# A change to a kernel

A Trainium2 kernel in raw Bass. Each change is traced through the code before it is run; then its result is given, and at the end why.

## The inputs

From the reference program:

~~~python
kernel_name = 'mk_xattn_ffn_d1_seqx_r2_6a9774'
~~~

The reference program's inputs, by name, type and shape:

~~~text
x: float32 [8, 512, 2048]
ctx_4096: float32 [8, 512, 2048]
L0_ffn_gate: float32 [8, 16]
L0_ffn_kernel: float32 [2048, 2048]
L0_ffn_bias: float32 [2048]
L0_ffn_lora_A: float32 [16, 32, 2048]
L0_ffn_lora_B: float32 [16, 2048, 32]
L0_ffn_lora_A_shared: float32 [32, 2048]
L0_ffn_lora_B_shared: float32 [2048, 32]
~~~

## The kernel

This version passes the check below. Parts that the changes do not touch are left out, as marked.

~~~python
from contextlib import ExitStack
import concourse.bass as bass
import numpy as np
from concourse import mybir
FP32 = mybir.dt.float32
FP16 = mybir.dt.float16
F32R = mybir.dt.float32r
U32 = mybir.dt.uint32
ALU = mybir.AluOpType
ACT = mybir.ActivationFunctionType
AXX = mybir.AxisListType.X
P = 128
B, L, D = 8, 512, 2048
TT = L // P
GC = 512
GPB = D // GC
NG = B * GPB
CT = GC // P
HALF = L // 2
TOPK = int(2 * np.log(L))
NT = B * TT
KT = D // P
# ... lines 23 to 27 left out
TSCALE = 2.0 ** 10
QSCALE = 2.0 ** 9
HSCALE = 1024.0
AXSCALE = 2.0 ** -21
ER, EI, OR, OI = range(4)
TURN = (2, 3, 0, 1)
# ... lines 34 to 37 left out
    even = 2 * np.pi * n * f / HALF
    odd = 2 * np.pi * n * (2 * f + 1) / L
# ... lines 40 to 51 left out
        return np.ascontiguousarray(a.reshape(2, P, 4, P).transpose(1, 0, 2, 3), dtype=dt)
# ... lines 53 to 55 left out
def ahead(b, g, k):
    c = (g + k) // GPB
    return (b + c if c else b), (g + k) % GPB
def piece(b, g, h):
    return 2 * GPB * b + 2 * g + h - GPB * B
def later(b, i):
    return not (isinstance(b, int) and b == 0 and i == 0)
def build(nc, x, ctx, gateT, w, bias, lora_a, lora_bT, lora_as, lora_bsT, fwd_tab, inv_tab, eye, rank_sel, nyq_mask, fwd_pair, out):
# ... lines 64 to 73 left out
    with ExitStack() as outer:
# ... lines 75 to 89 left out
        ps = outer.enter_context(nc.psum_tensor("ps", [P, 8, 512], FP32))
# ... lines 91 to 94 left out
        nyq = sb("nyq", [P, 1], FP32, mid)
# ... lines 96 to 113 left out
        with ExitStack() as st:
# ... lines 115 to 152 left out
            with nc.Block() as block:
# ... lines 154 to 203 left out
                def _(pe):
# ... lines 205 to 216 left out
                    for i in range(8):
                        if i >= 4:
                            pe.wait_ge(s_bt_out, i - 3)
                        for k in range(NLT):
                            last = nc.tensor.matmul(ps[:, 4 + i % 4, :],
# ... lines 222 to 226 left out
                def _(dve):
# ... lines 228 to 239 left out
                    for t in range(2 * TT):
                        dve.wait_ge(s_xs[t % TT], 16 * (t // TT + 1))
                        for c in range(TT):
                            last = nc.vector.bn_stats(bn[:, t, 6 * c:6 * c + 6], xs[:, t % TT, c * 512:(c + 1) * 512])
                        last.then_inc(s_xs_used, 1)
                    dve.wait_ge(s_xs_used, 2 * TT)
                    for t in range(2 * TT):
                        last = nc.vector.bn_aggr(mv[:, t, :], bn[:, t, :])
# ... lines 248 to 273 left out
        with ExitStack() as st:
# ... lines 275 to 282 left out
            spe = sb("spe", [P, 2, 2, 3, GC], FP32, st)
            spo = sb("spo", [P, 2, 2, 2, GC], FP32, st)
            mr = sb("mr", [P, 4, GC], FP32, st)
            mi = sb("mi", [P, 4, GC], FP32, st)
            mhr = sb("mhr", [P, 2, GC], FP32, st)
            mhi = sb("mhi", [P, 2, GC], FP32, st)
            cp = sb("cp", [P, 4, GC], FP32, st)
            op = sb("op", [P, 2, 4, GC], FP32, st)
            eo = sb("eo", [P, CT, L], FP32, st)
            cr = sb("cr", [P, CT, L], FP32, st)
            wd = sb("wd", [P, CT, L], FP32, st)
# ... lines 294 to 300 left out
            wsum = sb("wsum", [P, KT], FP32, st)
            wtop = sb("wtop", [P, 4], FP32, st)
# ... lines 303 to 315 left out
            s_wst = sem("s_wst", st)
# ... lines 317 to 334 left out
            cprod = sem("cprod", st)
            cp_sum = sem("cp_sum", st)
            cp_turn = sem("cp_turn", st)
            corr_spec = sem("corr_spec", st)
            corr_out = sem("corr_out", st)
# ... lines 340 to 345 left out
            exp_ok = sem("exp_ok", st)
# ... lines 347 to 351 left out
            w_spec = sem("w_spec", st)
            oprod = sem("oprod", st)
            pair_sum = sem("pair_sum", st)
            op_sum = sem("op_sum", st)
            hi_sum = sem("hi_sum", st)
# ... lines 357 to 362 left out
            wx_used = sem("wx_used", st)
            top_ok = sem("top_ok", st)
            topall_ok = sem("topall_ok", st)
            scale_ok = sem("scale_ok", st)
            wch_ok = sem("wch_ok", st)
            wcl_ok = sem("wcl_ok", st)
            with nc.Block() as block:
                @block.sync
                def _(sp):
# ... lines 372 to 383 left out
                    def load_weights(b, g, h):
                        sp.dma_start(wc[:, :], w_b[b - B // 2, g, :, h * (D // 2):(h + 1) * (D // 2)]).then_inc(s_wc, 16)
                    def store_weights(b, g, h):
                        m = piece(b, g, h)
                        sp.wait_ge(wch_ok, m + 1)
                        sp.wait_ge(wcl_ok, m + 1)
                        half_cols = slice(h * (D // 2), (h + 1) * (D // 2))
                        sp.dma_start(w_pair_b[0, b - B // 2, g, :, half_cols], wch[:, :]).then_inc(s_wst, 16)
                        sp.dma_start(w_pair_b[1, b - B // 2, g, :, half_cols], wcl).then_inc(s_wst, 16)
                    def step(b, g, more, lead, far, last, rows, convert):
                        n = GPB * b + g
                        if far:
                            load_row(*ahead(b, g, 3))
                            load_query(*ahead(b, g, 3))
                        if not convert:
                            sp.wait_ge(row_used, n + 1)
                            sp.dma_start(xrow[:, :], w_t[n]).then_inc(s_wx, 16)
                        elif rows:
                            sp.wait_ge(row_used, n + 1)
                            nb, nt = ahead(b, g, 1)
                            sp.dma_start(xrow[:, :], x_g[nb + 2, :, nt, :]).then_inc(s_xrow, 16)
                        if convert:
                            store_weights(b, g, 0)
                            sp.wait_ge(s_wst, 32 * piece(b, g, 0) + 32)
                            load_weights(b, g, 1)
                        if not last:
                            load_context(*ahead(b, g, 4))
                        if not convert:
# ... lines 412 to 427 stand in the diff
                    sp.wait_ge(a_spec, 4)
                    load_ctx(sp, 0, 2)
# ... lines 430 to 435 left out
                    with sp.Fori(1, B // 2) as b:
                        for g in range(GPB):
                            step(b, g, True, True, True, False, True, False)
                    load_weights(B // 2, 0, 0)
# ... lines 440 to 450 left out
                def _(pool):
# ... lines 452 to 458 left out
                    def rest_of_u(b, g):
                        m, k = GPB * b + g, g % 2
                        for i, h in enumerate((1, 0)):
                            pool.wait_ge(u_hi, 2 * m + i + 1)
                            nc.gpsimd.tensor_tensor(cgl[:, k, 2 * h:2 * h + 2, :], cg[:, k, 2 * h:2 * h + 2, :], uh[:, 2 * h:2 * h + 2, :],
                                                    ALU.subtract).then_inc(u_lo, 1)
                    def fold_q(b, g):
                        m, k = GPB * b + g, g % 2
                        if later(b, g):
                            pool.wait_ge(q_lo, 2 * m)
                        pool.wait_ge(q_norm, 4 * m + 4)
                        nc.gpsimd.tensor_tensor(qa[:, :, :], xg[:, k, 0:2, :], xg[:, k, 2:4, :], ALU.add).then_inc(q_fold, 1)
                        nc.gpsimd.tensor_tensor(xg[:, k, 0:2, :], xg[:, k, 0:2, :], xg[:, k, 2:4, :], ALU.subtract).then_inc(q_fold, 1)
                    def rest_of_q(b, g):
                        m, k = GPB * b + g, g % 2
                        pool.wait_ge(q_fold, 2 * m + 2)
                        for h, src in enumerate((qa[:, :, :], xg[:, k, 0:2, :])):
                            pool.wait_ge(q_hi, 2 * m + h + 1)
                            nc.gpsimd.tensor_tensor(ql[k][:, 2 * h:2 * h + 2, :], src, qh[:, 2 * h:2 * h + 2, :], ALU.subtract).then_inc(q_lo, 1)
                    def corr_sums(b, g):
                        m = GPB * b + g
# ... lines 480 to 501 stand in the diff
                                nc.gpsimd.tensor_tensor(op[:, 1, i, :], mhi[:, 0, :], mhi[:, 1, :], ALU.subtract).then_inc(op_sum, 1)
                    def next_rows(b):
# ... lines 504 to 507 left out
                        nc.gpsimd.tensor_tensor(nbn[:, :], nm1[:, :], rsn[:, :], ALU.mult).then_inc(rsn_ok, 1)
                    def step(b, g, more, lead, far, rows):
                        if more:
                            fold_q(*ahead(b, g, 2))
                        if lead:
                            corr_sums(*ahead(b, g, 1))
                        out_sums(b, g)
                        if far:
                            subtract_row(*ahead(b, g, 3))
                        if rows and g == GPB - 1:
                            next_rows(b)
                        if more:
                            rest_of_q(*ahead(b, g, 2))
                        if far:
                            rest_of_u(*ahead(b, g, 3))
# ... lines 523 to 549 left out
                def _(act):
                    def normalise(b, g):
# ... lines 552 to 559 left out
                        for t in range(TT):
                            nc.scalar.activation(xg[:, k, t, :], xg[:, k, t, :], ACT.Identity,
                                                 bias=nbb[:, t:t + 1], scale=rsb[:, t:t + 1]).then_inc(q_norm, 1)
                    def high_of_q(b, g):
                        m, k = GPB * b + g, g % 2
                        if later(b, g):
                            act.wait_ge(q_spec, 4 * m)
                        for h, src in enumerate((qa[:, :, :], xg[:, k, 0:2, :])):
                            act.wait_ge(q_fold, 2 * m + h + 1)
                            nc.scalar.activation(qh[:, 2 * h:2 * h + 2, :], src, ACT.Copy).then_inc(q_hi, 1)
                    def high_of_u(b, g):
                        m, k = GPB * b + g, g % 2
                        if later(b, g):
                            act.wait_ge(a_spec, 4 * m)
                        for i, h in enumerate((1, 0)):
                            act.wait_ge(u_sub, 2 * m + i + 1)
                            nc.scalar.activation(uh[:, 2 * h:2 * h + 2, :], cg[:, k, 2 * h:2 * h + 2, :], ACT.Copy).then_inc(u_hi, 1)
                    def turn_row(b, g):
                        m = GPB * b + g
                        act.wait_ge(cp_sum, 2 * m + 2)
                        nc.scalar.activation(cp[0:1, EI, :], cp[0:1, EI, :], ACT.Copy, scale=-1.0).then_inc(cp_turn, 1)
# ... lines 581 to 602 stand in the diff
                        nc.scalar.activation(nmax[:, :], m16[:, :, 0], ACT.Copy, scale=-1.0 / (QSCALE * TSCALE)).then_inc(nmax_ok, 1)
                        act.wait_ge(nmax_ok, m + 1)
                        for j in range(CT):
                            nc.scalar.activation(ps[:, j, :], cr[:, j, :], ACT.Exp, bias=nmax[:, j:j + 1],
                                                 scale=1.0 / (QSCALE * TSCALE)).then_inc(exp_ok, 1)
                    def sums_of_top(b, g):
                        m = GPB * b + g
                        act.wait_ge(top12_ok, m + 1)
                        for j in range(CT):
                            nc.scalar.activation(m12[:, j, :], m16[:, j, 0:TOPK], ACT.Exp, bias=nmax[:, j:j + 1],
                                                 scale=1.0 / (QSCALE * TSCALE), accum_out=zsum[:, j:j + 1]).then_inc(z_ok, 1)
                    def divide_w(b, g):
                        m = GPB * b + g
                        act.wait_ge(rz_ok, m + 1)
                        for j in range(CT):
                            act.wait_ge(exp_ok, 4 * m + j + 1)
                            nc.scalar.activation(ps[:, j, :], ps[:, j, :], ACT.Copy, scale=rz[:, j:j + 1]).then_inc(w_scaled, 1)
                    def transposed_out(b, g):
                        n = GPB * b + g
                        if later(b, g):
                            act.wait_ge(w_spec, 8 * n)
                        for k in range(4):
                            act.wait_ge(wt_spec, 4 * n + k + 1)
                            nc.scalar.activation(wt[:, 0, k, :], ps[:, k, :], ACT.Copy, scale=WSCALE).then_inc(wt_hi, 1)
                    def weights_high(b, g, h):
                        m = piece(b, g, h)
                        if not (isinstance(m, int) and m == 0):
                            act.wait_ge(s_wst, 32 * m)
                        act.wait_ge(s_wc, 16 * m + 16)
                        nc.scalar.activation(wch[:, :], wc[:, :], ACT.Copy, scale=w_scale[:, 0:1]).then_inc(wch_ok, 1)
                    def sum_of_weights(b, g):
                        n = GPB * b + g
                        act.wait_ge(s_wx, 16 * n + 16)
                        nc.scalar.activation(xrow[:, :], xrow[:, :], ACT.Abs, accum_out=wsum[:, bass.ds(n, 1)]).then_inc(wx_used, 1)
                    def row_statistics(b, g):
                        n = GPB * b + g
                        if g == 0 and later(b, g):
                            act.wait_ge(rsn_ok, 2 * b)
                        act.wait_ge(s_xrow, 16 * n + 16)
                        nc.scalar.activation(xrow[:, :], xrow[:, :], ACT.Copy, accum_out=rsum[:, g:g + 1]).then_inc(row_sum, 1)
                        act.wait_ge(row_sum, n + 1)
                        nc.scalar.activation(nm1[:, g:g + 1], rsum[:, g:g + 1], ACT.Copy, scale=-1.0 / D).then_inc(row_mean, 1)
                        act.wait_ge(row_mean, n + 1)
                        nc.scalar.activation(xrow[:, :], xrow[:, :], ACT.Square, bias=nm1[:, g:g + 1], accum_out=ssq[:, g:g + 1]).then_inc(row_used, 1)
                        if g == GPB - 1:
# ... lines 648 to 654 stand in the diff
                        if more:
                            high_of_q(*ahead(b, g, 2))
                        if rows:
                            row_statistics(b, g)
                        if lead:
                            turn_row(*ahead(b, g, 1))
                        if far:
# ... lines 662 to 680 stand in the diff
                    nc.scalar.activation(fth[:, :, :, :], ft[:, :, :, :], ACT.Copy).then_inc(tab_hi, 1)
                    nc.scalar.activation(fnh[:, :, :, :], ft[:, :, OR:OI + 1, :], ACT.Copy, scale=-1.0).then_inc(tab_hi, 1)
                    act.wait_ge(tab_lo, 1)
                    nc.scalar.activation(fnl[:, :, :, :], ftl[:, :, OR:OI + 1, :], ACT.Copy, scale=-1.0).then_inc(tab_hi, 1)
# ... lines 685 to 698 left out
                    exponentials(0, 0)
                    sums_of_top(0, 0)
                    divide_w(0, 0)
                    for g in range(GPB):
                        step(0, g, True, True, True, True, False)
                    with act.Fori(1, B // 2) as b:
                        for g in range(GPB):
                            step(b, g, True, True, True, True, False)
                    act.wait_ge(scale_ok, 1)
                    for g in range(GPB):
                        step(B // 2, g, True, True, True, True, True)
                    for g in range(GPB):
                        step(B - 3, g, True, True, True, True, True)
                    for g in range(GPB):
                        step(B - 2, g, True, True, True, False, True)
# ... lines 714 to 716 left out
                def _(pe):
                    def forward_u(kind, k, part, fresh):
                        for r in range(2):
                            row = 2 * part + r
                            if fresh or kind < OR:
                                high, rest = fth[:, r, kind, :], ftl[:, r, kind, :]
# ... lines 723 to 729 stand in the diff
                        for k in range(2):
                            for i, (tab, val) in enumerate(((0, 0), (1, 0), (0, 1))):
                                last = nc.tensor.matmul(ps[:, bank, :], fp[:, tab, k, kind, :], pair[val][:, 2 * part + k, :],
                                                        start=(k == 0 and i == 0), stop=(k == 1 and i == 2))
                        return last
                    def c_spectrum(b, g):
                        m, k = GPB * b + g, g % 2
                        pe.wait_ge(u_lo, 2 * m + 1)
                        for i in range(4):
                            if later(b, g):
                                pe.wait_ge(corr_out, 4 * m - 3 + i)
# ... lines 741 to 756 left out
                    def transpose_w(b, g):
                        n = GPB * b + g
                        pe.wait_ge(w_ready, 4 * n + 4)
                        for k in range(4):
                            for j in range(CT):
                                last = nc.tensor.transpose(ps[:, k, j * P:(j + 1) * P], wd[:, j, k * P:(k + 1) * P], ident[:, :])
                            last.then_inc(wt_spec, 1)
                    def weight_spectra(b, g, lead):
                        n = GPB * b + g
                        pe.wait_ge(wt_lo, 4 * n + 4)
                        for i in range(4):
                            forward_pair(i, (ER, EI)[i % 2], (wt[:, 0], wt[:, 1]), i // 2).then_inc(w_spec, 1)
                        if lead:
                            pe.wait_ge(cprod, 4 * n + 8)
                        for i in range(4):
                            forward_pair(4 + i, (OR, OI)[i % 2], (wt[:, 0], wt[:, 1]), i // 2).then_inc(w_spec, 1)
# ... lines 773 to 787 stand in the diff
                        n = GPB * b + g
                        pe.wait_ge(hi_sum, 2 * n + 2)
                        for t in TURN:
                            pe.wait_ge(op_sum, 6 * n + (4 if t > 1 else 6))
                            for s in range(4):
                                last = nc.tensor.matmul(ps[:, 4 + TURN[t], :], it[:, s, (t % 2) * P:(t % 2 + 1) * P], op[:, t // 2, s, :],
                                                        start=(s == 0), stop=(s == 3))
                            last.then_inc(out_spec, 1)
                    def step(b, g, more, lead):
                        transpose_w(b, g)
                        if lead:
                            q_spectrum(*ahead(b, g, 1))
                        weight_spectra(b, g, lead)
                        if lead:
                            correlation(*ahead(b, g, 1))
                        if more:
                            c_spectrum(*ahead(b, g, 2))
                            v_spectrum(*ahead(b, g, 2))
                        output(b, g)
# ... lines 807 to 817 left out
                    with pe.Fori(1, B - 1) as b:
                        for g in range(GPB):
                            step(b, g, True, True)
                    for g in range(GPB):
                        step(B - 1, g, g + 2 < GPB, g + 1 < GPB)
                @block.vector
# ... lines 824 to 846 stand in the diff
                        nc.vector.tensor_scalar(wtop[:, 2:3].bitcast(U32), wtop[:, 1:2].bitcast(U32), 0x7F800000, None, ALU.bitwise_and).then_inc(own, 1)
                        dve.wait_ge(own, 2)
                        nc.vector.reciprocal(wtop[:, 3:4], wtop[:, 2:3]).then_inc(own, 1)
                        nc.vector.tensor_scalar(w_back[:, :], wtop[:, 2:3], 1.0 / (16384.0 * HSCALE), None, ALU.mult)
                        dve.wait_ge(own, 3)
                        nc.vector.tensor_scalar(w_scale[:, :], wtop[:, 3:4], 16384.0, None, ALU.mult).then_inc(scale_ok, 1)
                    def w_rest(b, g):
                        n = GPB * b + g
                        if later(b, g):
                            dve.wait_ge(w_spec, 8 * n)
                        for k in range(4):
# ... lines 858 to 900 stand in the diff
                        for j in range(CT):
                            nc.vector.max(m16[:, j, 0:8], cr[:, j, :]).then_inc(own, 1)
                        for j in range(CT):
                            dve.wait_ge(own, 6 if j == 0 else j + 3)
                            nc.vector.match_replace(eo[:, j, :], m16[:, j, 0:8], cr[:, j, :], NEG).then_inc(max_ok if j == 0 else own, 1)
                        for i, j in enumerate((1, 2, 3, 0)):
                            dve.wait_ge(own, min(7 + i, 9))
                            nc.vector.max(m16[:, j, 8:16], eo[:, j, :]).then_inc(own, 1)
                        dve.wait_ge(own, 13)
                        nc.vector.memset(m16[:, :, TOPK:16], NEG).then_inc(own, 1)
# ... lines 911 to 919 stand in the diff
                            dve.wait_ge(w_scaled, 4 * m + j + 1)
                            nc.vector.scalar_tensor_tensor(out=wd[:, j, :], in0=eo[:, j, :], scalar=NEG, in1=ps[:, j, :],
                                                           op0=ALU.is_le, op1=ALU.mult).then_inc(w_ready, 1)
                    def add_output(b, g):
                        n = GPB * b + g
                        dve.wait_ge(s_xr, 16 * n + 16)
                        for i, t in enumerate(TURN):
# ... lines 927 to 955 stand in the diff
                        step(B - 1, g, g + 1 < GPB, True)
        mid.close()
        with ExitStack() as st:
            w_hi = sb("w_hi", [P, KT, D], FP16, st)
            w_lo = sb("w_lo", [P, KT, D], FP16, st)
            a_f = sb("a_f", [P, 2, KT, RANK], FP32, st)
            a_hi = sb("a_hi", [P, KT, 2, RANK], FP16, st)
            a_lo = sb("a_lo", [P, KT, 2, RANK], FP16, st)
            xt = sb("xt", [P, 2, D], FP32, st)
            h = sb("h", [P, D], FP32, st)
            h_hi = sb("h_hi", [P, 2, KT, P], FP16, st)
            h_lo = sb("h_lo", [P, 2, KT, P], FP16, st)
# ... lines 968 to 1008 left out
            with nc.Block() as block:
# ... lines 1010 to 1035 left out
                    def step(b, t, more):
                        n = TT * b + t
                        sp.wait_ge(y_ok, 4 * n + 4)
                        sp.dma_start(out_t[b, :, t, :], xt[:, t % 2, :]).then_inc(s_out[t % 2], 16)
                        if more:
                            if t == 0 and not (isinstance(b, int) and b == B - 1):
                                sp.wait_ge(ab_lo, 2 * b + 2)
                                load_ab(b + 1)
                            sp.wait_ge(s_out[t % 2], 16 * (2 * b + t // 2 + 1))
                            load(*ahead(b, t, 2))
                            if t == TT - 2 and not (isinstance(b, int) and b == B - 1):
                                sp.wait_ge(vl_ok, TT * b + TT)
                                load_last(b + 1)
# ... lines 1049 to 1076 left out
                def _(act):
# ... lines 1078 to 1098 left out
                    def high_of_ab(b):
# ... lines 1100 to 1102 left out
                        nc.scalar.activation(a_hi[:, :, :, :].rearrange("p k s r -> p s k r"), a_f[:, :, :, :], ACT.Copy,
                                             scale=a_scale[:, 0:1]).then_inc(ab_hi, 1)
# ... lines 1105 to 1107 left out
                    def step(b, t, more):
                        high_of_ax(b, t)
                        if more:
                            normalise(*ahead(b, t, 1))
                            if t == TT - 1:
                                high_of_ab(b + 1)
                            high_of_h(*ahead(b, t, 1))
# ... lines 1115 to 1126 left out
                def _(pe):
                    def transposes(b, t):
# ... lines 1129 to 1132 left out
                        for q in range(4):
                            for c in range(4):
                                i = 4 * q + c
                                last = nc.tensor.transpose(ps[:, 4 + q, c * P:(c + 1) * P], h[:, i * P:(i + 1) * P], ident[:, :])
                            last.then_inc(ht_spec, 1)
                    def adapter_in(b, t):
# ... lines 1139 to 1144 left out
                        for i in range(KT):
# ... lines 1146 to 1148 left out
                            last = nc.tensor.matmul(dst, h_lo[:, k, i, :], high, start=False, stop=(i == KT - 1))
                        last.then_inc(ax_spec, 1)
                    def chunk(b, t, c):
# ... lines 1152 to 1155 left out
                        for i in range(KT):
# ... lines 1157 to 1160 left out
                            last = nc.tensor.matmul(ps[:, c, :], h_lo[:, k, i, :], w_hi[:, i, cols], start=False, stop=(i == KT - 1))
# ... lines 1162 to 1174 left out
                    def step(b, t, more):
                        nxt = ahead(b, t, 1)
                        chunk(b, t, 0)
                        adapter_out(b, t)
                        chunk(b, t, 1)
                        if more:
                            transposes(*nxt)
                        chunk(b, t, 2)
                        chunk(b, t, 3)
                        if more:
                            adapter_in(*nxt)
# ... lines 1186 to 1195 left out
                def _(dve):
                    def statistics(b, t):
# ... lines 1198 to 1200 left out
                        for c in range(4):
                            last = nc.vector.bn_stats(bn2[:, c, :], xt[:, k, c * 512:(c + 1) * 512])
# ... lines 1203 to 1230 left out
                    def rest_of_ab(b):
                        dve.wait_ge(ab_hi, 2 * b + 1)
                        for s in range(2):
                            last = nc.vector.scalar_tensor_tensor(out=a_lo[:, :, s, :], in0=a_f[:, s, :, :], scalar=a_scale[:, 0:1],
# ... lines 1235 to 1256 left out
                    def step(b, t, more):
                        n, nxt = TT * b + t, ahead(b, t, 1)
                        rest_of_ax(b, t)
                        if more:
                            statistics(*nxt)
                        finish(b, t, 0)
                        dve.wait_ge(y_ok, 4 * n + 1)
                        add_adapter(b, t)
                        if more and t == TT - 1:
                            rest_of_ab(b + 1)
                        finish(b, t, 1)
                        if more:
                            rest_of_h(*nxt)
                        finish(b, t, 2)
                        finish(b, t, 3)
                        if more:
                            adapter(*nxt)
# ... lines 1274 to 1314 left out
~~~

## The check

Each version is built for the chip and then run in the instruction-level simulator with its race detector on. The run must end, and the outputs must be finite and agree with the reference within bounds. A version can fail by a data race, a semaphore race, a deadlock, NaN or inf, wrong values, a read of memory that it has not written, or a refusal by the build. The simulator fills memory that was never written with NaN and refuses most reads of bytes that still belong to an earlier tile.

## Change 1, to the kernel above

~~~diff
--- before.py
+++ after.py
@@ -412,16 +412,16 @@
                             sp.wait_ge(wx_used, n + 1)
                             nb, nt = ahead(b, g, 1)
                             sp.dma_start(xrow[:, :], x_g[nb + 2, :, nt, :]).then_inc(s_xrow, 16)
+                        if convert:
+                            store_weights(b, g, 1)
+                            if lead:
+                                sp.wait_ge(s_wst, 32 * piece(b, g, 1) + 32)
+                                load_weights(*ahead(b, g, 1), 0)
                         sp.wait_ge(out_add, 4 * n + 4)
                         sp.dma_start(x2_g[b, :, :, g * GC:(g + 1) * GC], xv[:, :, :]).then_inc(s_st, 16)
                         if lead:
                             sp.wait_ge(s_st, 16 * n + 16)
                             load_residual(*ahead(b, g, 1))
-                        if convert:
-                            store_weights(b, g, 1)
-                            if lead:
-                                sp.wait_ge(s_wst, 32 * piece(b, g, 1) + 32)
-                                load_weights(*ahead(b, g, 1), 0)
                     load_residual(0, 0)
                     sp.dma_start(xrow[:, :], x_g[2, :, 0, :]).then_inc(s_xrow, 16)
                     load_row(0, 1)
@@ -480,22 +480,26 @@
                         if later(b, g):
                             pool.wait_ge(corr_spec, 4 * m)
                         pool.wait_ge(cprod, 4 * m + 4)
-                        nc.gpsimd.tensor_tensor(cp[:, 0::2, :], mr[:, 0::2, :], mr[:, 1::2, :], ALU.add).then_inc(cp_sum, 1)
-                        nc.gpsimd.tensor_tensor(cp[:, 1::2, :], mi[:, 1::2, :], mi[:, 0::2, :], ALU.subtract).then_inc(cp_sum, 1)
+                        nc.gpsimd.tensor_tensor(cp[:, 0::2, :], eo[:, 0::2, :], eo[:, 1::2, :], ALU.add).then_inc(cp_sum, 1)
+                        nc.gpsimd.tensor_tensor(cp[:, 1::2, :], cr[:, 1::2, :], cr[:, 0::2, :], ALU.subtract).then_inc(cp_sum, 1)
                     def out_sums(b, g):
                         n = GPB * b + g
                         if later(b, g):
                             pool.wait_ge(out_spec, 4 * n)
-                        for h in range(2):
+                        for h, (re, im) in enumerate(((mr, mi), (wd, mr))):
                             r, i = 2 * h, 2 * h + 1
-                            pool.wait_ge(oprod, 8 * n + 4 * h + 1)
-                            nc.gpsimd.tensor_tensor(mr[:, 0:2, :], mr[:, 0:2, :], mr[:, 2:4, :], ALU.add).then_inc(pair_sum, 1)
-                            pool.wait_ge(oprod, 8 * n + 4 * h + 2)
-                            nc.gpsimd.tensor_tensor(mi[:, 0:2, :], mi[:, 0:2, :], mi[:, 2:4, :], ALU.add).then_inc(pair_sum, 1)
+                            pool.wait_ge(oprod, 8 * n + (1, 5)[h])
+                            nc.gpsimd.tensor_tensor(re[:, 0:2, :], re[:, 0:2, :], re[:, 2:4, :], ALU.add).then_inc(pair_sum, 1)
+                            if h == 0:
+                                pool.wait_ge(oprod, 8 * n + 2)
+                                nc.gpsimd.tensor_tensor(im[:, 0:2, :], im[:, 0:2, :], im[:, 2:4, :], ALU.add).then_inc(pair_sum, 1)
                             pool.wait_ge(pair_sum, 4 * n + 2 * h + 1)
-                            nc.gpsimd.tensor_tensor(op[:, 0, r, :], mr[:, 0, :], mr[:, 1, :], ALU.add).then_inc(op_sum, 1)
+                            nc.gpsimd.tensor_tensor(op[:, 0, r, :], re[:, 0, :], re[:, 1, :], ALU.add).then_inc(op_sum, 1)
+                            if h == 1:
+                                pool.wait_ge(oprod, 8 * n + 6)
+                                nc.gpsimd.tensor_tensor(im[:, 0:2, :], im[:, 0:2, :], im[:, 2:4, :], ALU.add).then_inc(pair_sum, 1)
                             pool.wait_ge(pair_sum, 4 * n + 2 * h + 2)
-                            nc.gpsimd.tensor_tensor(op[:, 0, i, :], mi[:, 0, :], mi[:, 1, :], ALU.subtract).then_inc(op_sum, 1)
+                            nc.gpsimd.tensor_tensor(op[:, 0, i, :], im[:, 0, :], im[:, 1, :], ALU.subtract).then_inc(op_sum, 1)
                             if h == 0:
                                 pool.wait_ge(oprod, 8 * n + 4)
                                 nc.gpsimd.tensor_tensor(op[:, 1, r, :], mhr[:, 0, :], mhr[:, 1, :], ALU.add).then_inc(op_sum, 1)
@@ -581,22 +585,27 @@
                     def store_spectrum(b, g, which):
                         m, k = GPB * b + g, g % 2
                         spec, kept = ((a_spec, v_out), (c_spec, c_out))[which]
+                        even, odd = TURN[0], TURN[2]
+                        if later(b, g) and later(b, g - 1):
+                            act.wait_ge(oprod, 8 * m - 12)
                         act.wait_ge(spec, 4 * m + 1)
-                        nc.scalar.activation(spe[:, k, which, 0::2, :], ps[:, ER, :].unsqueeze(1).broadcast_to([P, 2, GC]),
+                        nc.scalar.activation(spe[:, k, which, 0::2, :], ps[:, even, :].unsqueeze(1).broadcast_to([P, 2, GC]),
                                              ACT.Copy).then_inc(kept, 1)
                         act.wait_ge(spec, 4 * m + 2)
-                        nc.scalar.activation(spe[:, k, which, 1, :], ps[:, EI, :], ACT.Copy, scale=nyq[:, 0:1]).then_inc(kept, 1)
+                        nc.scalar.activation(spe[:, k, which, 1, :], ps[:, even + 1, :], ACT.Copy, scale=nyq[:, 0:1]).then_inc(kept, 1)
                         act.wait_ge(kept, 4 * m + 1)
-                        nc.scalar.activation(spe[0:1, k, which, 2, :], ps[0:1, EI, :], ACT.Copy).then_inc(kept, 1)
+                        nc.scalar.activation(spe[0:1, k, which, 2, :], ps[0:1, even + 1, :], ACT.Copy).then_inc(kept, 1)
+                        if later(b, g) and later(b, g - 1):
+                            act.wait_ge(oprod, 8 * m - 8)
                         act.wait_ge(spec, 4 * m + 4)
-                        nc.scalar.activation(spo[:, k, which, :, :], ps[:, OR:OI + 1, :], ACT.Copy, scale=(-1.0, 1.0)[which]).then_inc(kept, 1)
+                        nc.scalar.activation(spo[:, k, which, :, :], ps[:, odd:odd + 2, :], ACT.Copy, scale=(-1.0, 1.0)[which]).then_inc(kept, 1)
                     def corr_to_sbuf(b, g):
                         m = GPB * b + g
                         if later(b, g):
                             act.wait_ge(w_ready, 4 * m)
                         for j in range(CT):
                             act.wait_ge(corr_spec, 4 * m + j + 1)
-                            nc.scalar.activation(eo[:, j, :], ps[:, j, :], ACT.Copy).then_inc(corr_out, 1)
+                            nc.scalar.activation(eo[:, j, :], ps[:, TURN[j], :], ACT.Copy).then_inc(corr_out, 1)
                     def exponentials(b, g):
                         m = GPB * b + g
                         act.wait_ge(max_ok, m + 1)
@@ -648,7 +657,6 @@
                             act.wait_ge(row_used, n + 1)
                             nc.scalar.activation(ve1[:, :], ssq[:, :], ACT.Identity, bias=eps1[:, 0:1], scale=QSCALE ** -2 / D).then_inc(ve_ok, 1)
                     def step(b, g, more, lead, far, rows, convert):
-                        n = GPB * b + g
                         transposed_out(b, g)
                         if convert:
                             weights_high(b, g, 0)
@@ -662,19 +670,19 @@
                             normalise(*ahead(b, g, 3))
                         if lead:
                             corr_to_sbuf(*ahead(b, g, 1))
+                        if convert:
+                            weights_high(b, g, 1)
                         if more:
-                            act.wait_ge(oprod, 8 * n + 8)
                             store_spectrum(*ahead(b, g, 2), 1)
                             store_spectrum(*ahead(b, g, 2), 0)
+                        if lead:
+                            exponentials(*ahead(b, g, 1))
                         if far:
                             high_of_u(*ahead(b, g, 3))
                         if lead:
-                            exponentials(*ahead(b, g, 1))
                             sums_of_top(*ahead(b, g, 1))
                             divide_w(*ahead(b, g, 1))
-                        if convert:
-                            weights_high(b, g, 1)
-                        else:
+                        if not convert:
                             sum_of_weights(b, g)
                     act.wait_ge(eps_ok, 1)
                     act.wait_ge(s_tabs, 64)
@@ -723,7 +731,7 @@
                             else:
                                 high, rest = fnh[:, r, kind - OR, :], fnl[:, r, kind - OR, :]
                             for i, (tab, val) in enumerate(((high, uh[:, row, :]), (rest, uh[:, row, :]), (high, cgl[:, k, row, :]))):
-                                last = nc.tensor.matmul(ps[:, kind, :], tab, val, start=(fresh and r == 0 and i == 0),
+                                last = nc.tensor.matmul(ps[:, TURN[kind], :], tab, val, start=(fresh and r == 0 and i == 0),
                                                         stop=(r == 1 and i == 2), skip_group_check=not fresh)
                         return last
                     def forward_pair(bank, kind, pair, part):
@@ -773,15 +781,15 @@
                     def correlation(b, g):
                         m = GPB * b + g
                         pe.wait_ge(cp_turn, m + 1)
-                        if later(b, g):
-                            pe.wait_ge(oprod, 8 * m - 4)
-                        else:
+                        if not later(b, g):
                             pe.wait_ge(v_out, 4)
                         for j in range(CT):
+                            if later(b, g):
+                                pe.wait_ge(oprod, 8 * m - (6 if j < 2 else 4))
                             for h in range(2):
                                 for i in range(2):
                                     s = 2 * h + i
-                                    last = nc.tensor.matmul(ps[:, j, h * HALF:(h + 1) * HALF], cp[:, s, j * P:(j + 1) * P],
+                                    last = nc.tensor.matmul(ps[:, TURN[j], h * HALF:(h + 1) * HALF], cp[:, s, j * P:(j + 1) * P],
                                                             it[:, s, :], start=(i == 0), stop=(i == 1))
                             last.then_inc(corr_spec, 1)
                     def output(b, g):
@@ -824,23 +832,24 @@
                 def _(dve):
                     def corr_products(b, g):
                         m, k = GPB * b + g, g % 2
-                        if later(b, g) and later(b, g - 1):
-                            dve.wait_ge(op_sum, 6 * m - 6)
                         dve.wait_ge(v_out, 4 * m + 4)
                         dve.wait_ge(q_spec, 4 * m + 2)
-                        nc.vector.tensor_tensor(mr[:, 0:2, :], ps[:, 4:6, :], spe[:, k, 0, 0:2, :], ALU.mult).then_inc(cprod, 1)
-                        nc.vector.tensor_tensor(mi[:, 0:2, :], ps[:, 4:6, :], spe[:, k, 0, 1:3, :], ALU.mult).then_inc(cprod, 1)
+                        nc.vector.tensor_tensor(eo[:, 0:2, :], ps[:, 4:6, :], spe[:, k, 0, 0:2, :], ALU.mult).then_inc(cprod, 1)
+                        if later(b, g):
+                            dve.wait_ge(exp_ok, 4 * m)
+                        nc.vector.tensor_tensor(cr[:, 0:2, :], ps[:, 4:6, :], spe[:, k, 0, 1:3, :], ALU.mult).then_inc(cprod, 1)
                         dve.wait_ge(q_spec, 4 * m + 4)
-                        nc.vector.tensor_tensor(mr[:, 2:4, :], ps[:, 6:8, :], spo[:, k, 0, :, :], ALU.mult).then_inc(cprod, 1)
-                        nc.vector.tensor_tensor(mi[:, 2:4, :], ps[:, 6:8, :], spo[:, k, 0, ::-1, :], ALU.mult).then_inc(cprod, 1)
+                        nc.vector.tensor_tensor(eo[:, 2:4, :], ps[:, 6:8, :], spo[:, k, 0, :, :], ALU.mult).then_inc(cprod, 1)
+                        nc.vector.tensor_tensor(cr[:, 2:4, :], ps[:, 6:8, :], spo[:, k, 0, ::-1, :], ALU.mult).then_inc(cprod, 1)
                     def weights_rest(b, g, h):
                         dve.wait_ge(wch_ok, piece(b, g, h) + 1)
                         nc.vector.scalar_tensor_tensor(out=wcl, in0=wc[:, :], scalar=w_scale[:, 0:1], in1=wch[:, :],
                                                        op0=ALU.mult, op1=ALU.subtract).then_inc(wcl_ok, 1)
+                    def largest_weight():
+                        dve.wait_ge(wx_used, KT)
+                        nc.vector.tensor_reduce(wtop[:, 0:1], wsum[:, :], AXX, ALU.max).then_inc(top_ok, 1)
                     def weight_scales():
                         dve.sem_clear(own)
-                        dve.wait_ge(wx_used, KT)
-                        nc.vector.tensor_reduce(wtop[:, 0:1], wsum[:, :], AXX, ALU.max).then_inc(top_ok, 1)
                         dve.wait_ge(topall_ok, 1)
                         nc.vector.tensor_scalar(wtop[:, 1:2], wtop[:, 1:2], 1e-30, None, ALU.max).then_inc(own, 1)
                         dve.wait_ge(own, 1)
@@ -858,43 +867,42 @@
                             dve.wait_ge(wt_hi, 4 * n + k + 1)
                             nc.vector.scalar_tensor_tensor(out=wt[:, 1, k, :], in0=ps[:, k, :], scalar=WSCALE, in1=wt[:, 0, k, :],
                                                            op0=ALU.mult, op1=ALU.subtract).then_inc(wt_lo, 1)
-                    def out_products(b, g, lead):
+                    def products_even(b, g):
                         n, k = GPB * b + g, g % 2
+                        split = "p (a r) c -> p a r c"
+                        both = ps[:, 0:4, :].rearrange(split, a=2)
                         dve.wait_ge(c_out, 4 * n + 4)
+                        if later(b, g):
+                            dve.wait_ge(op_sum, 6 * n)
+                        dve.wait_ge(w_spec, 8 * n + 4)
+                        nc.vector.tensor_tensor(mr[:, :, :].rearrange(split, a=2), both, spe[:, k, :, 0:2, :], ALU.mult).then_inc(oprod, 1)
+                        nc.vector.tensor_tensor(mi[:, :, :].rearrange(split, a=2), both, spe[:, k, :, 1:3, :], ALU.mult).then_inc(oprod, 1)
+                        nc.vector.tensor_tensor(mhr[:, :, :], ps[:, 0:2, :], spe[:, k, 1, 0:2, :], ALU.mult).then_inc(oprod, 1)
+                        nc.vector.tensor_tensor(mhi[:, :, :], ps[:, 0:2, :], spe[:, k, 1, 1:3, :], ALU.mult).then_inc(oprod, 1)
+                    def products_odd(b, g, lead):
+                        n, k = GPB * b + g, g % 2
                         split = "p (a r) c -> p a r c"
-                        for h in range(2):
-                            if h == 0:
-                                dve.wait_ge(cp_sum, 2 * n + (4 if lead else 2))
-                            else:
-                                dve.wait_ge(op_sum, 6 * n + 1)
-                            dve.wait_ge(w_spec, 8 * n + 4 * h + 4)
-                            bank = 4 * h
-                            wl, wlh = ps[:, bank:bank + 2, :], ps[:, bank:bank + 4, :].rearrange(split, a=2)
-                            if h == 0:
-                                v_r, v_i, z_r, z_i = spe[:, k, :, 0:2, :], spe[:, k, :, 1:3, :], spe[:, k, 1, 0:2, :], spe[:, k, 1, 1:3, :]
-                            else:
-                                v_r, v_i, z_r, z_i = spo[:, k, :, :, :], spo[:, k, :, ::-1, :], spo[:, k, 1, :, :], spo[:, k, 1, ::-1, :]
-                            nc.vector.tensor_tensor(mr[:, :, :].rearrange(split, a=2), wlh, v_r, ALU.mult).then_inc(oprod, 1)
-                            if h == 1:
-                                dve.wait_ge(op_sum, 6 * n + 2)
-                            nc.vector.tensor_tensor(mi[:, :, :].rearrange(split, a=2), wlh, v_i, ALU.mult).then_inc(oprod, 1)
-                            if h == 0:
-                                nc.vector.tensor_tensor(mhr[:, :, :], wl, z_r, ALU.mult).then_inc(oprod, 1)
-                                nc.vector.tensor_tensor(mhi[:, :, :], wl, z_i, ALU.mult).then_inc(oprod, 1)
-                        dve.wait_ge(op_sum, 6 * n + 4)
-                        nc.vector.tensor_tensor(mhr[:, 1, :], ps[:, 5, :], spo[:, k, 1, 1, :], ALU.mult)
-                        nc.vector.tensor_tensor(mhi[:, 1, :], ps[:, 5, :], spo[:, k, 1, 0, :], ALU.mult)
+                        both = ps[:, 4:8, :].rearrange(split, a=2)
+                        dve.wait_ge(w_spec, 8 * n + 8)
+                        nc.vector.tensor_tensor(wd[:, :, :].rearrange(split, a=2), both, spo[:, k, :, :, :], ALU.mult).then_inc(oprod, 1)
+                        dve.wait_ge(cp_sum, 2 * n + (4 if lead else 2))
+                        nc.vector.tensor_tensor(cr[:, 0, :], ps[:, 5, :], spo[:, k, 1, 1, :], ALU.mult)
+                        nc.vector.tensor_tensor(cr[:, 1, :], ps[:, 5, :], spo[:, k, 1, 0, :], ALU.mult)
+                        dve.wait_ge(op_sum, 6 * n + 1)
+                        nc.vector.tensor_tensor(mr[:, :, :].rearrange(split, a=2), both, spo[:, k, :, ::-1, :], ALU.mult).then_inc(oprod, 1)
                         dve.wait_ge(oprod, 8 * n + 6)
                         nc.vector.tensor_tensor(ps[:, 6, :], ps[:, 4, :], spo[:, k, 1, 0, :], ALU.mult).then_inc(oprod, 1)
                         nc.vector.tensor_tensor(ps[:, 7, :], ps[:, 4, :], spo[:, k, 1, 1, :], ALU.mult).then_inc(oprod, 1)
                         dve.wait_ge(oprod, 8 * n + 7)
-                        nc.vector.tensor_tensor(op[:, 1, OR, :], ps[:, 6, :], mhr[:, 1, :], ALU.add).then_inc(hi_sum, 1)
+                        nc.vector.tensor_tensor(op[:, 1, OR, :], ps[:, 6, :], cr[:, 0, :], ALU.add).then_inc(hi_sum, 1)
                         dve.wait_ge(oprod, 8 * n + 8)
-                        nc.vector.tensor_tensor(op[:, 1, OI, :], ps[:, 7, :], mhi[:, 1, :], ALU.subtract).then_inc(hi_sum, 1)
-                    def top_lags(b, g):
+                        nc.vector.tensor_tensor(op[:, 1, OI, :], ps[:, 7, :], cr[:, 1, :], ALU.subtract).then_inc(hi_sum, 1)
+                    def top_lags(b, g, convert):
                         m = GPB * b + g
                         dve.sem_clear(own)
                         dve.wait_ge(corr_out, 4 * m + 4)
+                        if later(b, g):
+                            dve.wait_ge(hi_sum, 2 * m)
                         nc.vector.tensor_tensor(cr[:, :, 0:HALF], eo[:, :, 0:HALF], eo[:, :, HALF:L], ALU.add).then_inc(own, 1)
                         nc.vector.tensor_tensor(cr[:, :, HALF:L], eo[:, :, 0:HALF], eo[:, :, HALF:L], ALU.subtract).then_inc(own, 1)
                         dve.wait_ge(own, 2)
@@ -911,9 +919,12 @@
                         dve.wait_ge(own, 14)
                         for j in range(CT):
                             nc.vector.match_replace(eo[:, j, :], m16[:, j, 8:16], eo[:, j, :], NEG).then_inc(top12_ok if j == 0 else own, 1)
+                        if convert:
+                            weights_rest(*convert, 1)
                         dve.wait_ge(z_ok, 4 * m + 4)
                         if later(b, g):
                             dve.wait_ge(wt_spec, 4 * m)
+                            dve.wait_ge(op_sum, 6 * m - 1)
                         nc.vector.reciprocal(rz[:, :], zsum[:, :]).then_inc(rz_ok, 1)
                         for j in range(CT):
                             dve.wait_ge(own, max(15, 14 + j))
@@ -927,29 +938,34 @@
                             dve.wait_ge(out_spec, 4 * n + i + 1)
                             nc.vector.scalar_tensor_tensor(out=xv[:, t, :], in0=ps[:, 4 + i, :], scalar=1.0 / (WSCALE * TSCALE),
                                                            in1=xv[:, t, :], op0=ALU.mult, op1=ALU.add).then_inc(out_add, 1)
-                    def step(b, g, lead, convert):
+                    def step(b, g, lead, convert, first=False):
                         w_rest(b, g)
                         if lead:
                             corr_products(*ahead(b, g, 1))
+                        if first:
+                            weight_scales()
                         if convert:
                             weights_rest(b, g, 0)
-                        out_products(b, g, lead)
+                        products_even(b, g)
+                        products_odd(b, g, lead)
                         if lead:
-                            top_lags(*ahead(b, g, 1))
+                            top_lags(*ahead(b, g, 1), (b, g) if convert else None)
+                        elif convert:
+                            weights_rest(b, g, 1)
                         add_output(b, g)
-                        if convert:
-                            weights_rest(b, g, 1)
                     dve.wait_ge(tab_hi, 1)
                     nc.vector.tensor_tensor(ftl[:, :, :, :], ft[:, :, :, :], fth[:, :, :, :], ALU.subtract).then_inc(tab_lo, 1)
                     corr_products(0, 0)
-                    top_lags(0, 0)
+                    top_lags(0, 0, None)
                     for g in range(GPB):
                         step(0, g, True, False)
                     with dve.Fori(1, B // 2) as b:
                         for g in range(GPB):
                             step(b, g, True, False)
-                    weight_scales()
-                    with dve.Fori(B // 2, B - 1) as b:
+                    largest_weight()
+                    for g in range(GPB):
+                        step(B // 2, g, True, True, g == 0)
+                    with dve.Fori(B // 2 + 1, B - 1) as b:
                         for g in range(GPB):
                             step(b, g, True, True)
                     for g in range(GPB):
~~~

### Trace

1. The hunks, in order.
- SP `step`: `store_weights(b, g, 1)` and the next `load_weights` move ahead of the `out_add` wait (`wc`, `wch`, `wcl`, `s_wst`).
- Pool: `corr_sums` reads `eo`/`cr`; `out_sums` takes pairs `(mr, mi)` then `(wd, mr)`, with waits on `oprod` and `pair_sum`.
- Act `store_spectrum`/`corr_to_sbuf`: banks turned through `TURN`, waits `oprod` 8m-12 and 8m-8.
- Act `step`: the `oprod` wait goes, `weights_high(b, g, 1)` and `exponentials` come earlier.
- PE: `forward_u` and `correlation` write `ps[:, TURN[...], :]`; `correlation` waits per j.
- DVE: `corr_products` writes `eo`/`cr`; `largest_weight` is split from `weight_scales`; `out_products` becomes `products_even`/`products_odd`; `top_lags` gains waits and a `weights_rest`; `step` gains `first`, and `weight_scales()` moves inside the step of b = B//2, g = 0.

2. Do the turned banks agree on both sides? `TURN = (2, 3, 0, 1)`: `forward_u` puts ER, EI in banks 2, 3 and OR, OI in 0, 1. `store_spectrum` reads `even = 2`, `even + 1 = 3`, and `odd:odd + 2` = 0:2. `correlation` j = 0..3 writes 2, 3, 0, 1, and `corr_to_sbuf` reads `TURN[j]`. They agree. The wait `corr_out, 4 * m - 3 + i` frees one turned bank per i, in that order. The kind order inside `c_spectrum` is left out.

3. Can `correlation` overwrite banks still being read? Take n = 5, m = 6: j < 2 waits `oprod` 42 = 8*5+2, j >= 2 waits 44. In `products_even` the first two multiplies read `ps[:, 0:4, :]` (41, 42) and the last two read only `ps[:, 0:2, :]` (43, 44). Banks 2, 3 are free at 42 and banks 0, 1 at 44, which closes it.

4. `store_spectrum` at n = 5 has m = 7 and k = 1, the slot that products of n = 5 read. It waits 8*7-12 = 44 for `spe`, whose last reader is `mhi` at 44, and 48 for `spo`, whose last reader is the `ps[:, 7, :]` multiply at 48. The two `cr` multiplies have no increment but precede those on VectorE's strict FIFO. For m = 0, 1 the guard skips, and no products have yet used either slot. This closes.

5. Are the new scratch buffers free? `wd` at n: `products_odd` waits `w_spec` 8n+8, and PE issues those spectra only after `wt_lo`, behind the transposes that read `wd`. Pool's last read of `wd` is op sum 5 of the step (`op[:, 0, 2, :]`); `top_lags(n+1)` waits `op_sum` 6(n+1)-1 = 6n+5 before writing `wd`. `mr` is rewritten after `op_sum` 6n+1, the sum that reads the old `mr`. `products_even` waits `op_sum` 6n for the rest.

6. `cr`: `corr_products(m)` waits `exp_ok` 4m before its first write, so act's Exp reads of `cr` are done. `products_odd` waits `cp_sum` 2n+4, so pool has read the correlation products out of `eo` and `cr`. Its `cr[:, 0:2, :]` values are read after `oprod` 8n+6 by the same engine, and `top_lags` waits `hi_sum` 2m before overwriting them. `corr_to_sbuf` writes `eo` only after `corr_spec`, which follows `cp_turn` and `cp_sum`. No gap is found.

7. `out_sums` count: `pair_sum` per step goes re 1, im 2, re 3, im 4; the waits are 4n+1, 4n+2, 4n+3, 4n+4. `oprod` 5 is `wd` and 6 is `mr`, matching `(1, 5)[h]` and 8n+6. These match.

8. Does the earlier `exponentials` on act block anything? It waits `max_ok` from `top_lags(n+1)`, which follows the products of n. Those need `op_sum` from `out_sums(n)`, which pool runs before its `rest_of_u` wait on `u_hi`. `high_of_u` after it therefore delays but does not lock. `weights_high(b, g, 1)` needs the load that SP issues after `store_weights(b, g, 0)`, which needs `weights_rest(b, g, 0)`, placed before `products_even`. The second `weights_rest` in `top_lags` follows it. No cycle is printed there; the waits in `load_row`, `load_query` and `load_context` are left out.

9. The semaphore `own`: `weight_scales` now clears it after the previous `top_lags`, whose waits reach `max(15, 14 + 3)` = 17, after all increments. Its own three increments are all waited for (`own` 1, 2, 3) before the next clear. This closes.

10. Who waits for `scale_ok`, now that its producer moved? Act's main sequence, untouched by any hunk, is: the Fori over 1..B//2, then `act.wait_ge(scale_ok, 1)`, then `step(B // 2, 0, ...)`. That step starts with `transposed_out(b, g)`, the printed source of `wt_hi`.

11. DVE runs `largest_weight()`, then `step(B // 2, 0, True, True, True)`. Inside, the order is `w_rest(b, g)`, `corr_products(...)`, then `if first: weight_scales()`. With B = 8, GPB = 4: n = 16, and `w_rest` at k = 0 executes `dve.wait_ge(wt_hi, 4 * n + k + 1)` = 65.

12. What is `wt_hi` then? Act's completed steps n = 0..15 give four each, 64 in all. The 65th comes from `transposed_out(4, 0)`, behind act's wait for `scale_ok` 1. The printed increment of `scale_ok` is the last line of `weight_scales`, which DVE reaches only after `wt_hi` 65. Act waits for DVE and DVE waits for act.

13. Could the left-out lines break the cycle? The act sequence around the wait is printed without a gap up to `step(B // 2, ...)`, and DVE's order is printed in the diff. A hidden increment of either semaphore would also disturb counts such as 4n+k+1 or the readiness of `w_scale`, so nothing printed supports one. Before the change `weight_scales()` stood ahead of the B//2 loop, before any wait on `wt_hi` 65, so act was released.

14. Weighing: the bank turning and the buffer moves close on printed waits. The cycle of steps 10 to 12 is independent of timing and is met at n = 16, with finite and ordered work before it. The forecast is a deadlock between act's `act.wait_ge(scale_ok, 1)` and DVE's `w_rest` wait on `wt_hi` 65.

Verdict before the run: it deadlocks (chance of passing: 3 in 100).

### Result

The version deadlocked.

~~~text
DeadlockException: Deadlock detected!
simulate(): machine quiescent with 46 timeline(s) still parked — deadlock:
  core 0 I-1649: parked on SemWait { wait: SyncWait { sync_type: semaphore, id: 153, ant_name: Some("cprod"), wait_mode: sem_ge_reg, wait_value: None, wait_reg: Some("Pool_tmp_1646") }, receive_overhead_ns: 35 }
  core 0 I-3239: parked on SemWait { wait: SyncWait { sync_type: semaphore, id: 184, ant_name: Some("scale_ok"), wait_mode: sem_ge_imm, wait_value: Some(1), wait_reg: None }, receive_overhead_ns: 4 }
  core 0 I-5518: parked on SemWait { wait: SyncWait { sync_type: semaphore, id: 169, ant_name: Some("wt_lo"), wait_mode: sem_ge_reg, wait_value: None, wait_reg: Some("PE_tmp_5453") }, receive_overhead_ns: 29 }
[cut]
~~~

## Trying a fix

Steps 10 to 12 found it: the message parks one instruction on `scale_ok` with value 1, act's wait. The cut message shows no `wt_hi` line. Act must enter step n = 16 and run `transposed_out` first; the wait belongs immediately before `w_scale` is first read, in `weights_high`.

~~~diff
--- before.py
+++ after.py
@@ -638,4 +638,6 @@
                         if not (isinstance(m, int) and m == 0):
                             act.wait_ge(s_wst, 32 * m)
+                        else:
+                            act.wait_ge(scale_ok, 1)
                         act.wait_ge(s_wc, 16 * m + 16)
                         nc.scalar.activation(wch[:, :], wc[:, :], ACT.Copy, scale=w_scale[:, 0:1]).then_inc(wch_ok, 1)
@@ -713,5 +715,4 @@
                         for g in range(GPB):
                             step(b, g, True, True, True, True, False)
-                    act.wait_ge(scale_ok, 1)
                     for g in range(GPB):
                         step(B // 2, g, True, True, True, True, True)
~~~

`piece(4, 0, 0)` is the plain integer 0, so the wait runs once, after `transposed_out` has supplied `wt_hi` 65 to 68. DVE can then pass `w_rest` and `corr_products` and reach `weight_scales`. Later `w_scale` reads follow on act. The printed order shows no second cycle. What remains is the left-out producer of `topall_ok`, the placement of `wcl`, and any race that the deadlock hid; these are modest risks. Chance of passing: 85 in 100.

The patched version passed the check.

The run confirms that the cycle is gone and that no later fault stops the simulator; the patched version was not run on a chip. The patch cures the fault and gives up neither an overlap nor a part of the change. The wait could equally stand in act's `step`, between `transposed_out(b, g)` and `weights_high(b, g, 0)`. Calling `weight_scales()` ahead of `w_rest` would also cure it, but puts the call back where it stood before the change.

## Why change 1 failed

The rule comes from the code: two in-order streams deadlock when each waits for an increment that stands behind the other's wait. Before the change, `weight_scales()` stood ahead of DVE's whole B // 2 loop, so it released act without needing anything from act's next step. A chip would hang too: the Trainium skill's hang page lists unsatisfiable semaphore waits as a cause. Not run there.

The trace in hindsight. Steps 10 to 12 decided it, and they hold: the parked wait on `scale_ok` confirms act's side. DVE's side follows from the code and from the pass once the wait moved. Recounted: 42 and 44 in step 3, 44 and 48 in step 4, 6n+5 in step 5, 17 in step 9, 65 in step 11.

Step 13's doubt about unseen lines is settled by the parked wait and by the pass. Steps 2 to 9 concern lines that the patched version keeps, so the simulator raised no objection to those waits. Step 8's closing rested partly on left-out waits in `load_row`, `load_query` and `load_context`, and the pass shows that they close no cycle in the simulator.

To carry over. When a one-time setup is moved from before a loop into its first step, list the waits that now stand before it and check that none needs an increment that stands behind another engine's wait for the setup's semaphore. Where one does, move the consumer's wait down, at most to the first use, so that the needed increment stands ahead of it, or keep the setup ahead of the wait that needs the increment.
